# A change to a kernel

A Trainium2 kernel in raw Bass. Each change is traced through the code before it is run; then its result is given, and at the end why.

## The inputs

The reference program's inputs, by name, type and shape:

~~~text
L0_attn_x: float32 [2, 2048, 256]
L0_attn_Wq: float32 [256, 256]
L0_attn_bq: float32 [256]
L0_attn_Wk: float32 [256, 256]
L0_attn_bk: float32 [256]
L0_attn_Wv: float32 [256, 256]
L0_attn_bv: float32 [256]
L0_attn_Wo: float32 [256, 256]
L0_attn_bo: float32 [256]
L0_ffn_gamma_x: float32 [256]
L0_ffn_gamma_slot: float32 [256]
L0_ffn_slot_embeds: float32 [8, 128, 256]
L0_ffn_w1: float32 [256, 1024]
L0_ffn_w2: float32 [1024, 256]
L0_c: float32 [2, 256]
L0_wmod: float32 [256, 1536]
L1_attn_ln_gamma: float32 [256]
L1_attn_ln_beta: float32 [256]
L1_attn_W_in: float32 [256, 1160]
L1_attn_b_in: float32 [1160]
L1_attn_A_log: float32 [8]
L1_attn_D_skip: float32 [8]
L1_attn_dt_bias: float32 [8]
L1_attn_W_out: float32 [512, 256]
L1_attn_b_out: float32 [256]
L1_ffn_gate_w: float32 [16, 256]
L1_ffn_Wg: float32 [16, 512, 256]
L1_ffn_Wu: float32 [16, 512, 256]
L1_ffn_Wd: float32 [16, 256, 512]
L1_ffn_Ws_g: float32 [512, 256]
L1_ffn_Ws_u: float32 [512, 256]
L1_ffn_Ws_d: float32 [256, 512]
L1_c: float32 [2, 256]
L1_wmod: float32 [256, 1536]
~~~

## The kernel

This version passes the check below. Parts that the changes do not touch are left out, as marked.

~~~python
import concourse.bass as bass
from concourse import mybir
from collections import namedtuple
from contextlib import ExitStack
F32 = mybir.dt.float32
BF16 = mybir.dt.bfloat16
I32 = mybir.dt.int32
ALU = mybir.AluOpType
FR = mybir.dt.float32r
ACT = mybir.ActivationFunctionType
AX = mybir.AxisListType.X
P = 128
B, T, C = 2, 2048, 256
# ... lines 14 to 16 left out
GT = 4
GW = GT * P
NG = NTB // GT
# ... lines 20 to 75 left out
def attention(nc, m, w):
    scale = float(C) ** -0.5
    with ExitStack() as ctx:
# ... lines 79 to 131 left out
        names = ("centred normed weighed summed along rowed s_ready top_done lifted nmax_done exp_done t_ready hi_done lo_done "
                 "pv_done rden_done x_done part_done ones_set shaped c_in slots_in fold_in qk_in silu spread_out fold_ps raw_done small_ps "
                 "small_done gated v_high v_low sgn stats stat_chain powed vrow_sum gated_rows stored opened squared clamped "
                 "se_powed gammaed embedded gx_in gx_done row_centred row_normed row_squared row_clamped row_powed row_done").split()
# ... lines 136 to 306 left out
        def _(pe):
# ... lines 308 to 380 left out
            def scores(n):
                p, j = own_q(n)
                it = ROWS[n][1]
                pe.wait_ge(s["lo_done"], at["v", group_of[n], GT // 2 - 1] + 1)
                alone = short[n] and n and short[n - 1]
                if n == 0:
                    pe.wait_ge(s["raw_done"], 3)
                    pe.wait_ge(s["small_done"], 1)
                    pe.wait_ge(s["shaped"], 2)
                if n >= 2 or n and not alone:
                    pe.wait_ge(s["exp_done"], n - 1 if alone else n)
                for g in range(blocks[n]):
                    a, z = columns(n, g)
                    off = skipped(n, g)
                    dst = pS[:, bank[n] + a:bank[n] + z]
                    cols = slice(key(n) * P + a - lead(n), key(n) * P + z - lead(n))
                    for k in range(CH):
                        qt = slice(j * P, (j + 1) * P)
                        if k and g == 0:
                            nm, lo = min(it + 1, 2), max(1 - it, 0) * P
                            nc.tensor.matmul(dst[:, 0:nm * P - off], m.identb[:], m.mask[:, lo + off:2 * P], start=False, stop=False)
                        last = exact_matmul(nc, dst, qh[p % 2][:, k, qt], ql[p % 2][:, k, qt], kh[:, k, cols], kl[:, k, cols],
                                            k == 0, k == CH - 1)
                    last.then_inc(s["s_ready"], 1)
# ... lines 405 to 423 left out
            for n in range(-1, NT):
# ... lines 425 to 431 left out
                if n + 1 < NT:
                    scores(n + 1)
# ... lines 434 to 764 left out
def soft_mixture(nc, m, w):
    with ExitStack() as ctx:
# ... lines 767 to 809 left out
        m.upto, cumT, m.after, m.ones = [placed(n, [P, P], kept + 22 * KB + k * KB // 2) for k, n in enumerate(("upto", "cumT", "after", "ones"))]
# ... lines 811 to 834 left out
        m.last_rows = [uh_[1][:, q % 2] for q in range(PAIRS - 2, PAIRS)]
        m.last_gate, m.last_bout = umod[1][:, GA], ubout[1]
# ... lines 837 to 848 left out
        names = ("stat_chain stat_powed centred normed squared clamped powed xn_done xT_ready xT_high xT_low "
                 "l_ready part_done max_done nmax_done exp_done raw_done top_done t_ready t_copied_a t_copied_d sl_ready rsum_done sl_scaled e_high "
                 "h_ready h_done y_ready y_done ones_done mt_ready rmax_done tops_kept tops_in shifted p_done o_ready "
                 "crs_done x_done w_in x_out x_back st_done small_in mods_in u_bias u_chain u_pow "
                 "u_cent u_h u_st u_mv u_var u_pow2 u_nb u_un u_add u_gate u_x u_last "
                 "win_in winh winl wout_in gates_in wog wogh ones_set shaped bias_in bb_in u0_in "
                 "vectors_in f_exp f_u f_chain f_log f_dA f_cum f_sums f_kept f_turned f_cumT f_out").split()
# ... lines 856 to 907 left out
        def _(sp):
# ... lines 909 to 913 left out
            def state_mods(b):
                sp.dma_start(umod[b][:], m.mod_dram[1][b, SA:GA + 1, :].partition_broadcast(P)).then_inc(s["mods_in"], 16)
                sp.dma_start(ubout[b][:], w["b_out"].partition_broadcast(P)).then_inc(s["mods_in"], 16)
# ... lines 917 to 1039 left out
        def _(dve):
# ... lines 1041 to 1172 left out
            def state_rows(b, q):
                n = b * PAIRS + q
                h = rows_of(b, q)
                dve.wait_ge(s["mods_in"], 32 * (b + 1))
# ... lines 1177 to 1433 left out
        def _(act):
# ... lines 1435 to 1455 left out
            def hidden_high(a, j):
                act.wait_ge(s["h_done"], a * HT + j + 1)
# ... lines 1458 to 1481 left out
            def gelu(b, a, j):
# ... lines 1483 to 1485 left out
                nc.scalar.activation(hid[:, j, :], pL[:, j % 4 * 512:(j % 4 + 1) * 512], ACT.Gelu).then_inc(s["h_done"], 1)
            def weights(b, e):
                act.wait_ge(s["shifted"], b * E + e + 1)
                nc.scalar.activation(raw[e][:], raw[e][:], ACT.Exp).then_inc(s["p_done"], 1)
# ... lines 1490 to 1545 left out
            for b in range(B):
# ... lines 1547 to 1590 left out
                for e in range(early):
                    weights(b, e)
# ... lines 1593 to 1596 left out
                for e in range(early, E):
                    weights(b, e)
# ... lines 1599 to 1620 left out
        def _(pe):
# ... lines 1622 to 1668 left out
            def hidden(b, a, j):
                n = b * SH * HT + a * HT + j
                if a or j >= 4:
                    pe.wait_ge(s["h_done"], n - 3)
# ... lines 1673 to 1682 left out
            def outputs(b, et):
                if et >= 2:
                    pe.wait_ge(s["y_done"], b * E + et - 1)
                of = slice(et % ES * P, (et % ES + 1) * P)
                for j in range(HT):
                    if b:
                        last = nc.tensor.matmul(pO[:, et % 2, 0:C], hid[:, j, of], w2[:, j, :], start=j == 0, stop=j == HT - 1)
                    else:
                        if et % ES == 0:
                            pe.wait_ge(s["xT_low"], part_no["hid", et // ES * HT + j])
                        last = exact_matmul(nc, pO[:, et % 2, 0:C], hid_high[j][:, of], hid_low[:, j, of], w2h[:, j, :], w2l[:, j, :],
                                            j == 0, j == HT - 1)
                last.then_inc(s["y_ready"], 1)
# ... lines 1696 to 1736 left out
            def cumulate(k):
                pe.wait_ge(s["f_dA"], k + 1)
                pe.wait_ge(s["shaped"], 2)
                pe.wait_ge(s["h_done"], B * SH * HT)
# ... lines 1741 to 1750 left out
            for b in range(B):
# ... lines 1752 to 1794 left out
                if b:
                    pe.wait_ge(s["h_done"], b * SH * HT + HT)
                for et in range(ES):
                    outputs(b, et)
# ... lines 1799 to 1806 left out
                if b:
                    pe.wait_ge(s["h_done"], (b + 1) * SH * HT)
                for et in range(ES, E):
                    outputs(b, et)
# ... lines 1811 to 1867 left out
def state_space(nc, m, w):
    with ExitStack() as ctx:
# ... lines 1870 to 1879 left out
        xs, dtx, xw, xD, zr, y = [wide6[:, k] for k in range(6)]
# ... lines 1881 to 1890 left out
        py, pip, pyT = ps("g_py", [P, 512]), ps("g_pip", [P, 1024]), ps("g_pyT", [P, 512])
        pi, pst = pip[:, 0:512], pip[:, 512:1024]
        from_state = pip[:].rearrange("p (a n) -> p a n", n=INNER // 2)[:, 0:4:3, :].rearrange("p a (h d) -> p a h d", d=HD)
        po = pyT[:, 0:C]
        hx = m.hx
        late = slice(NTB + m.decayed, NT)
        NL = (NTB - m.decayed) * HEADS
        neg, cumT = sb("g_neg", [P, HEADS]), m.late_cumT
        f_e, f_u, f_d, f_z, f_l, f_dA, f_cum = [sb("g_f" + n, [P, NL]) for n in ("e", "u", "d", "z", "l", "dA", "cum")]
        by_head = lambda v: v[:].rearrange("p (t h) -> p t h", h=HEADS)
        dt_, wdt_, ecum_, cums_ = [m.cs[:, late, k, :] for k in range(4)]
        gw, minus_gw = sb("h_gw", [P, CH, EX]), sb("h_mgw", [P, CH, EX])
        mv, rs = sb("h_mv", [P, 2, 2]), sb("h_rs", [P, 2, 1])
        mn, sm, ex = sb("h_mn", [P, 2, 1]), sb("h_sm", [P, 2, 1]), sb("h_ex", [P, 2, EX])
        pT, pg, pS = pi[:, 0:CH * P], py[:, 0:EX], pst[:, 0:P]
        f_pc, f_ps, f_pt, f_pT = pst[:, P:P + NL], pst[:, 2 * P:2 * P + NL], pst[:, 3 * P:3 * P + NL], pbt[0:NL, 3 * P:4 * P]
        staged = lambda n: (n + 1) // B * 48
# ... lines 1908 to 1914 stand in the diff
        late_names = "f_exp f_neg f_u f_chain f_log f_dA f_cum f_sums f_kept f_turned f_cumT f_out".split()
        s = {n: sem("g_" + n) for n in names}
        late_s = {n: nc.alloc_semaphore("g_" + n) for n in late_names}
        s |= late_s
        u_in = [sem(f"g_u_in{k}") for k in range(2 * B)]
        cs_in = [sem(f"g_cs_in{b}") for b in range(B)]
        rows_out, kept_out = [], []
        block = ctx.enter_context(nc.Block())
        heads = lambda t: t.rearrange("p (h d) -> p h d", h=HEADS)
        wide = lambda col: col.unsqueeze(2).to_broadcast([P, HEADS, HD])
        halved = lambda t: t.rearrange("p (a h d) -> p a h d", a=2, d=HD)
        by_half = lambda col: col.rearrange("p (a h) -> p a h", a=2).unsqueeze(3).to_broadcast([P, 2, HEADS // 2, HD])
        half_heads = lambda t: t.rearrange("p (h d) -> p h d", d=HD)
        half_wide = lambda col: col.unsqueeze(2).to_broadcast([P, HEADS // 2, HD])
        NJ = NTB * B
        LAST = NJ + 8
        SPLITS = range(24, 30)
        PRIMED = 3
        tile = lambda n: n % B * NTB + n // B
# ... lines 1934 to 1939 stand in the diff
            def products(n):
                b = n % B
                pool.wait_ge(s["xs_copied"], n + 1)
# ... lines 1943 to 1948 stand in the diff
                b = n % B
                if 0 <= n - B < B:
                    pool.wait_ge(s["t2_done"], n - 1)
                pool.wait_ge(s["added"], carried(n - 1))
                nc.gpsimd.tensor_tensor(heads(xD[:, b]), heads(xs[:, b]), wide(dskip[:]), ALU.mult).then_inc(s["xD_done"], 1)
            def add_skip(n):
                b = n % B
                pool.wait_ge(s["xD_done"], n + 1)
                pool.wait_ge(s["t2_done"], n + 1)
                nc.gpsimd.tensor_tensor(y[:, b], y[:, b], xD[:, b], ALU.add).then_inc(s["added"], 1)
            def fade(n):
                b = n % B
                pool.wait_ge(cs_in[b], staged(n))
                pool.wait_ge(s["h_done"], n - 1)
                pool.wait_ge(s["i_ready"], carried(n + 1))
                nc.gpsimd.tensor_tensor(half_heads(H[:, b]), half_heads(H[:, b]), half_wide(et[:, b]), ALU.mult).then_inc(s["hs_done"], 1)
            def gate(n):
                b = n % B
                pool.wait_ge(s["t2_done"], n + 1)
                pool.wait_ge(s["added"], carried(n + 1))
                nc.gpsimd.tensor_tensor(y[:, b], y[:, b], zr[:, b], ALU.mult).then_inc(s["yg_done"], 1)
# ... lines 1970 to 1973 left out
                g = nc.gpsimd
                g.iota(m.bits, pattern=[[1, BITS]], base=0, channel_multiplier=0).then_inc(s["shifts"], 1)
                g.iota(m.io, pattern=[[1, RADIX]], base=0, channel_multiplier=0, allow_small_or_imprecise_dtypes=True)
                g.iota(m.lid, pattern=[[0, 1]], base=0, channel_multiplier=1, allow_small_or_imprecise_dtypes=True)
            nc.clear_and_free_semaphores(m.mixture_sems)
            s.update({n: sem("g_" + n) for n in row_names})
            rows_out.extend(sem(f"g_rows{q}") for q in range(HB))
            kept_out.extend(sem(f"g_kept_out{k}") for k in range(2))
            pool.wait_ge(s["loaded"], 16)
            pool.wait_ge(s["f_chain"], 6)
            products(0)
            skip(0)
            for n in range(LAST):
                if n == 2:
                    constants()
                if n == 16:
# ... lines 1990 to 2002 stand in the diff
        @block.sync
        def _(sp):
            sp.dma_start(neg[:], w["A_log"].partition_broadcast(P)).then_inc(s["a_in"], 16)
            sp.dma_start(dskip[:], w["D_skip"].partition_broadcast(P)).then_inc(s["loaded"], 16)
            def inputs(k):
                cols = slice(k * T // 2, (k + 1) * T // 2)
                for parity in range(2):
                    if k >= 2:
                        sp.wait_ge(m.u_out[parity], 16 * (NTB // 4 * B - (2 if k == 2 else 0)))
                sp.dma_start(m.uT[:, :, cols], m.uT_dram[:, :, cols]).then_inc(u_in[k], 16)
            def stage(n):
                b, t = n % B, tile(n)
                if tile(n) == late.start:
                    sp.wait_ge(s["f_kept"], 1)
                    sp.wait_ge(s["f_out"], 16)
                if n >= B:
                    sp.wait_ge(s["dd_done"], (n - 1) * HEADS)
                    sp.wait_ge(s["t1_done"], carried(n - 1))
                    sp.wait_ge(s["hs_done"], carried(n - 1))
# ... lines 2022 to 2026 left out
            def rows(r):
                sp.wait_ge(s["sc_done"], r + 1)
                late_row = r >= NJ - HB
                sp.dma_start(m.y_dram[:, tile(r), :], m.x[:, tile(r), :]).then_inc(m.kept_late if late_row else kept_out[r // (NJ // 2)], 16)
# ... lines 2031 to 2035 left out
            sp.dma_start(gw[:], w["gate_wT"].rearrange("(h p) n -> p h n", p=P)).then_inc(s["gate_in"], 16)
# ... lines 2037 to 2041 left out
            sp.dma_start(m.mod[:, :, SB:GB + 1, :].rearrange("p b m c -> p b (m c)"),
                         m.mod_dram[1][:, SB:GB + 1, :].rearrange("b m c -> b (m c)").partition_broadcast(P)).then_inc(s["mods_in"], 16)
# ... lines 2044 to 2048 left out
            for n in range(5, LAST):
# ... lines 2050 to 2054 left out
            for q in range(HB):
                sp.wait_ge(rows_out[q], 16 * (NJ // HB - 1))
            sp.wait_ge(kept_out[0], 16 * NJ // 2)
            sp.wait_ge(kept_out[1], 16 * (NJ // 2 - HB))
        @block.scalar
        def _(act):
# ... lines 2061 to 2065 left out
            def evacuate(n):
                b = n % B
                act.wait_ge(s["first_slab"], n)
                act.wait_ge(s["st_ready"], max(n - 1, 0))
                nc.scalar.copy(bc[:, b, 0, 0:STATE], pbc[:, 0:STATE])
                nc.scalar.copy(bc[:, b, 1].rearrange("p (a n) -> p a n", a=2), over(pbc[:, STATE:2 * STATE], 2)).then_inc(s["bc_copied"], 1)
                if is_job(n - 5):
                    weights(n - 5)
                act.wait_ge(s["ip_ready"], n)
                act.wait_ge(s["xD_done"], max(n - 1, 0))
# ... lines 2076 to 2078 left out
                act.wait_ge(s["yg_done"], max(n - 1, 0))
                nc.scalar.activation(zr[:, b], pz[:], ACT.Tanh, scale=0.5).then_inc(s["th_done"], 1)
# ... lines 2081 to 2083 left out
            def gate_bias(n):
                act.wait_ge(s["zr_done"], n)
                act.wait_ge(s["xs_copied"], n)
                nc.scalar.copy(m.pL[:, P:P + 2 * SLAB], m.bias[:, 0:2 * SLAB]).then_inc(s["pz_set"], 1)
            def y_high(n):
                act.wait_ge(s["yT_ready"], n + 1)
                act.wait_ge(s["o_ready"], n)
                nc.scalar.copy(yh[:].rearrange("p k t -> p (k t)"), pyT[:]).then_inc(s["yh_done"], 1)
            def by_state(n):
                act.wait_ge(s["bt_ready"], n + 1)
                act.wait_ge(s["i_ready"], carried(n - 1))
# ... lines 2095 to 2108 left out
            def copy_turned(r):
                act.wait_ge(s["hT_ready"], r + 1)
                nc.scalar.copy(m.hT[:, :, tile(r) * P:(tile(r) + 1) * P],
                               pT.rearrange("p (k t) -> p k t", k=CH)).then_inc(s["hT_copied"], 1)
            def weights(r):
                act.wait_ge(s["mn_done"], r + 1)
                act.wait_ge(s["sc_done"], max(r - 1, 0))
                act.wait_ge(s["bt2_done"], max(r - 1, 0))
                nc.scalar.activation(ex[:, r % 2], pg, ACT.Exp, bias=mn[:, r % 2], scale=-1.0,
                                     accum_out=sm[:, r % 2]).then_inc(s["ex_done"], 1)
            def scores(r):
                act.wait_ge(s["rc_done"], r + 1)
                act.wait_ge(s["s_ready"], max(r // B - 1, 0))
                at = r // B // GT * RX + r % B * EX
                nc.scalar.activation(by_tile[:, r // B % 2, at:at + EX], ex[:, r % 2], ACT.Copy,
                                     scale=sm[:, r % 2]).then_inc(s["bt2_done"], 1)
            def late_exp():
                nc.scalar.activation(by_head(f_e), m.dt[:, late], ACT.Abs).then_inc(s["f_exp"], 1)
                act.wait_ge(s["f_exp"], 1)
                nc.scalar.activation(f_e[:], f_e[:], ACT.Exp, scale=-1.0).then_inc(s["f_exp"], 1)
                act.wait_ge(s["a_in"], 16)
                nc.scalar.activation(neg[:], neg[:], ACT.Exp).then_inc(s["f_neg"], 1)
            def negated_gate():
                act.wait_ge(s["gate_in"], 16)
                nc.scalar.mul(minus_gw[:], gw[:], -1.0).then_inc(s["gate_done"], 1)
            def late_log():
                act.wait_ge(s["f_u"], 1)
                nc.scalar.activation(f_l[:], f_u[:], ACT.Ln).then_inc(s["f_log"], 1)
            def late_sums():
                act.wait_ge(s["f_cum"], 1)
                nc.scalar.activation(ecum_, f_pc.rearrange("p (t h) -> p t h", h=HEADS), ACT.Exp)
                for half in HALVES:
                    nc.scalar.activation(m.etot[half.rows, late], f_pt[half.rows].rearrange("p (t h) -> p t h", h=HEADS)[:, :, half.heads], ACT.Exp)
                act.wait_ge(s["f_chain"], 1)
# ... lines 2143 to 2149 stand in the diff
                    act.wait_ge(s["shared_in"], 48)
                    act.wait_ge(kept_out[0], 16 * NJ // 2)
                    act.wait_ge(s["normed"], NJ // 2)
                c = k % CH
                dst, src = ((m.wgh, m.wg), (m.wuh, m.wu), (m.first_high[0], m.hT))[k // CH]
                nc.scalar.copy(dst[:, c], src[:, c, 0:GW]).then_inc(s["split_high"], 1)
            high(1)
            act.wait_ge(s["zeroed"], 1)
            evacuate(0)
# ... lines 2159 to 2165 stand in the diff
                    scores(n - 5)
                if is_job(n + 1):
                    evacuate(n + 1)
                elif is_job(n - 4):
                    weights(n - 4)
                if is_job(n - 1):
                    y_high(n - 1)
                if is_job(n + 1):
                    by_state(n + 1)
                if n == 0:
                    high(2)
                if is_job(n + 1):
                    decay(n + 1)
                if n == 2:
                    late_sums()
                if n == 1:
                    late_log()
                if n == 2:
                    negated_gate()
                if is_job(n - 3):
# ... lines 2186 to 2195 stand in the diff
            def low(n):
                dve.wait_ge(s["uh_done"], n)
                if n >= 2:
                    dve.wait_ge(s["ip_ready"], n - 2)
                nc.vector.tensor_tensor(ul[:, n % B], turned(n), uh[:, n % B].bitcast(F32),
                                        ALU.subtract).then_inc(s["ul_done"], 1)
            def gates(n):
                dve.wait_ge(s["th_done"], n + 1)
                nc.vector.scalar_tensor_tensor(out=zr[:, n % B], in0=zr[:, n % B], scalar=1.0, in1=pz[:],
                                               op0=ALU.add, op1=ALU.mult).then_inc(s["zr_done"], 1)
            def masked(n):
                dve.wait_ge(s["g_ready"], n + 1)
                nc.vector.tensor_tensor(gm[:, n % B], pbt[:, 2 * P:3 * P], m.upto[:], ALU.mult).then_inc(s["gm_done"], 1)
            def weigh(n):
                dve.wait_ge(s["le_done"], n + 1)
                dve.wait_ge(s["gm_done"], n + 1)
                dve.wait_ge(s["y_ready"], n)
                nc.vector.tensor_tensor(mt, le[:, n % B], over(gm[:, n % B], HEADS), ALU.mult).then_inc(s["m_done"], 1)
            def initial(n):
                b = n % B
                dve.wait_ge(s["i_ready"], carried(n + 1))
                nc.vector.tensor_tensor(halved(y[:, b]), from_state, by_half(cs[:, b, 2]), ALU.mult).then_inc(s["t1_done"], 1)
            def last_residual(i, part):
                tiles = slice(NT - 4 + 2 * i, NT - 2 + 2 * i)
                h, xq = m.last_rows[i], m.x[:, tiles, :]
                if part == 0:
                    nc.vector.tensor_tensor(h, h, over(m.last_bout[:], 2), ALU.add).then_inc(s["last_rows"], 1)
                if part == 1:
                    dve.wait_ge(s["last_rows"], 3 * i + 1)
                    nc.vector.tensor_tensor(h, h, over(m.last_gate, 2), ALU.mult).then_inc(s["last_rows"], 1)
                if part == 2:
                    dve.wait_ge(s["last_rows"], 3 * i + 2)
                    nc.vector.tensor_tensor(xq, xq, h, ALU.add).then_inc(s["last_rows"], 1)
            def y_low(n):
                dve.wait_ge(s["yh_done"], n + 1)
                if n == 0:
                    dve.wait_ge(s["last_rows"], 6)
                nc.vector.tensor_tensor(yl[:].rearrange("p k t -> p (k t)"), pyT[:],
                                        yh[:].rearrange("p k t -> p (k t)").bitcast(F32), ALU.subtract).then_inc(s["yl_done"], 1)
            def update(n):
                b = n % B
                dve.wait_ge(s["st_ready"], n + 1)
                if n < B:
                    nc.vector.tensor_copy(H[:, b], pst[:, 0:INNER // 2]).then_inc(s["h_done"], 1)
                    return
                dve.wait_ge(s["hs_done"], carried(n + 1))
                nc.vector.tensor_tensor(H[:, b], H[:, b], pst[:, 0:INNER // 2], ALU.add).then_inc(s["h_done"], 1)
            def sums(n):
                b = n % B
                dve.wait_ge(s["y_ready"], n + 1)
                if n < B:
                    dve.wait_ge(s["xD_done"], n + 1)
                    dve.wait_ge(s["last_rows"], 3 * n + 3)
                    nc.vector.tensor_tensor(y[:, b], py[:], xD[:, b], ALU.add).then_inc(s["t2_done"], 1)
# ... lines 2250 to 2255 stand in the diff
                dve.wait_ge(s["last_rows"], 6)
                nc.vector.tensor_tensor(xt, xt, po, ALU.add).then_inc(s["x_done"], 1)
                dve.wait_ge(s["x_done"], n + 1)
                nc.vector.bn_stats(m.st[:, tile(n), :], xt).then_inc(s["stats"], 1)
            def variance(r):
                dve.wait_ge(s["stats"], r + 1)
                dve.wait_ge(s["normed"], max(r - 1, 0))
                nc.vector.bn_aggr(mv[:, r % 2], m.st[:, tile(r), :]).then_inc(s["mv_done"], 1)
                dve.wait_ge(s["mv_done"], r + 1)
                nc.vector.tensor_scalar(rs[:, r % 2], mv[:, r % 2, 1:2], LN_EPS, None, ALU.add).then_inc(s["ve_done"], 1)
            def normalise(r):
                row = hx[:, r % HB, 0:C]
                dve.wait_ge(s["mods_in"], 16)
                if r >= HB:
                    dve.wait_ge(rows_out[r % HB], r // HB * 16)
                nc.vector.scalar_tensor_tensor(out=row, in0=m.x[:, tile(r), :], scalar=mv[:, r % 2, 0:1], in1=m.mod[:, r % B, CB, :],
                                               op0=ALU.subtract, op1=ALU.mult).then_inc(s["scaled"], 1)
                dve.wait_ge(s["scaled"], r + 1)
                dve.wait_ge(s["powed"], r + 1)
                nc.vector.scalar_tensor_tensor(out=row, in0=row, scalar=rs[:, r % 2], in1=m.mod[:, r % B, SB, :],
                                               op0=ALU.mult, op1=ALU.add).then_inc(s["normed"], 1)
            def least_logit(r):
                dve.wait_ge(s["lg_ready"], r + 1)
                dve.wait_ge(s["ex_done"], max(r - 1, 0))
                nc.vector.tensor_reduce(mn[:, r % 2], pg, AX, ALU.min).then_inc(s["mn_done"], 1)
            def shares(r):
                dve.wait_ge(s["ex_done"], r + 1)
                nc.vector.reciprocal(sm[:, r % 2], sm[:, r % 2]).then_inc(s["rc_done"], 1)
                dve.wait_ge(s["rc_done"], r + 1)
                nc.vector.tensor_scalar(hx[:, r % HB, C:ROW], ex[:, r % 2], sm[:, r % 2], None, ALU.mult).then_inc(s["sc_done"], 1)
            def keep_scores(u):
                dve.wait_ge(s["s_ready"], u + 1)
                quarter = slice(u // GT * RX, (u // GT + 1) * RX)
                nc.vector.tensor_copy(m.sc[quarter, u % GT * P:(u % GT + 1) * P], pS[quarter, :]).then_inc(s["s_copied"], 1)
# ... lines 2290 to 2332 left out
            def first_gain(f):
                if f == 0:
                    dve.wait_ge(s["shared_in"], 48)
                    dve.wait_ge(s["mods_in"], 16)
                nc.vector.tensor_tensor(m.wd[:, f], m.wd[:, f], m.mod[:, 0, GB, :], ALU.mult)
            def first_hidden(f):
                dve.wait_ge(s["first_gelu"], f + 1)
                dve.wait_ge(s["t2_done"], NJ)
                nc.vector.tensor_tensor(m.shared_hid[:, 0, f], xw[:, f], first[1][f][:], ALU.mult)
# ... lines 2342 to 2345 left out
                nc.vector.tensor_tensor(m.bits, m.base.to_broadcast([P, BITS]), m.bits, ALU.logical_shift_right)
            identq = m.ident[:].rearrange("p (q r) -> p q r", r=RX)
            def same_expert():
                nc.vector.tensor_reduce(m.same[:, 0, :], identq.rearrange("p q r -> p r q"), AX, ALU.add).then_inc(s["groups"], 1)
                dve.wait_ge(s["groups"], 1)
                nc.vector.tensor_copy(m.same[:, 1:GT, :], m.same[:, 0:1, :].to_broadcast([P, GT - 1, RX]))
            def quarters_below():
                nc.vector.memset(m.below[:, 0, :], 0.0)
                nc.vector.tensor_copy(m.below[:, 1, :], identq[:, 0, :]).then_inc(s["below0"], 1)
                dve.wait_ge(s["below0"], 1)
                nc.vector.tensor_tensor(m.below[:, 2, :], m.below[:, 1, :], identq[:, 1, :], ALU.add).then_inc(s["below1"], 1)
                dve.wait_ge(s["below1"], 1)
                nc.vector.tensor_tensor(m.below[:, 3, :], m.below[:, 2, :], identq[:, 2, :], ALU.add)
            low(1)
            gates(0)
            late_ratio()
            for k in range(2):
# ... lines 2363 to 2369 stand in the diff
                    shares(n - 5)
                if n % B and is_job(n - 7):
                    keep_scores((n - 7) // B)
                if is_job(n):
                    weigh(n)
                if is_job(n - 4):
                    least_logit(n - 4)
                if n < PRIMED - 1:
                    gates(n + 1)
                if is_job(n + 2):
                    low(n + 2)
                if n < B:
                    for part in range(3):
                        last_residual(n, part)
                if is_job(n - 3):
                    normalise(n - 3)
                if is_job(n) and n >= B:
                    initial(n)
                if is_job(n - 1):
                    y_low(n - 1)
                if n >= PRIMED - 1 and is_job(n + 1):
# ... lines 2391 to 2397 stand in the diff
                    masked(n + 1)
                if n == 2:
                    late_kept()
                if is_job(n - 1):
                    finish(n - 1)
                if n == 1:
                    late_sizes()
                if n == 6:
                    bit_values()
                if n == 8:
                    same_expert()
                if n == 10:
                    quarters_below()
                if n - SPLITS[0] + 2 in range(FT):
# ... lines 2412 to 2420 stand in the diff
                if is_job(n - 4):
                    logits(n - 4)
                if n % B and is_job(n - 6):
                    by_expert((n - 7) // B)
            def project(n):
                b = n % B
                pe.wait_ge(s["ul_done"], n)
                pe.wait_ge(s["px_set"], n)
                for i in (2, 0, 1):
                    if i == 0:
                        pe.wait_ge(s["pz_set"], n)
                        if n == 1:
                            correlate(0)
                    if i == 1 and is_job(n - 5):
                        logits(n - 5)
                    cols = slice(i * SLAB, (i + 1) * SLAB)
# ... lines 2437 to 2443 left out
            def state_rows(n):
                for k in range(2):
                    last = nc.tensor.transpose(pbt[:, k * P:(k + 1) * P], bc[:, n % B, k, :], m.ident[:])
                last.then_inc(s["bt_ready"], 1)
            def await_bc(n):
                pe.wait_ge(s["bc_copied"], n + 1)
                pe.wait_ge(s["gm_done"], n)
            def correlate(n):
                b = n % B
                pe.wait_ge(s["bt_copied"], n + 1)
                nc.tensor.matmul(pbt[:, 2 * P:3 * P], bcT[:, b, 0, :], bcT[:, b, 1, :], start=True, stop=True).then_inc(s["g_ready"], 1)
            def turn_y(n):
                pe.wait_ge(s["yg_done"], n + 1)
                pe.wait_ge(s["x_done"], n)
                for k in range(INNER // P):
                    last = nc.tensor.transpose(pyT[:, k * P:(k + 1) * P], y[:, n % B, k * P:(k + 1) * P], m.ident[:])
# ... lines 2460 to 2466 stand in the diff
                if n == 3:
                    pe.wait_ge(s["f_kept"], 1)
                for half, dst in zip(HALVES, (pi[:, 0:INNER // 2], pst[:, INNER // 2:INNER])):
                    last = nc.tensor.matmul(dst, bcT[half.rows, b, 1, :], H[half.rows, b], start=True, stop=True)
                last.then_inc(s["i_ready"], 1)
            def states(n):
                b = n % B
                pe.wait_ge(s["xw_done"], n + 1)
                pe.wait_ge(s["t1_done"], carried(n + 1))
                for half in HALVES:
                    last = nc.tensor.matmul(pst[half.rows, 0:INNER // 2], bc[:, b, 0, 0:STATE], xw[:, b, half.cols], start=True, stop=True)
                last.then_inc(s["st_ready"], 1)
            def within(n):
                b = n % B
                pe.wait_ge(s["m_done"], n + 1)
                pe.wait_ge(s["dtx_done"], n + 1)
                pe.wait_ge(s["t2_done"], n)
                pe.wait_ge(s["ex_done"], max(n - 3, 0))
                for h in range(HEADS):
                    for half in HALVES:
                        last = nc.tensor.matmul(py[half.rows, h * HD:(h + 1) * HD], mt[:, h, half.rows], dtx[:, b, h * HD:(h + 1) * HD],
                                                start=True, stop=True)
                last.then_inc(s["y_ready"], 1)
            def outputs(n):
                b = n % B
                pe.wait_ge(s["yl_done"], n + 1)
                for k in range(INNER // P):
                    last = exact_matmul(nc, po, yh[:, k, :], yl[:, k, :], wogh[:, b, k, :], wogl[:, b, k, :],
                                        k == 0, k == INNER // P - 1)
                last.then_inc(s["o_ready"], 1)
            def turn_rows(r):
                pe.wait_ge(s["normed"], r + 1)
                pe.wait_ge(s["hT_copied"], r)
                pe.wait_ge(s["t1_done"], carried(min(r + 4, NJ)))
                for k in range(CH):
                    last = nc.tensor.transpose(pT[:, k * P:(k + 1) * P], hx[:, r % HB, k * P:(k + 1) * P], m.ident[:])
                last.then_inc(s["hT_ready"], 1)
            def logits(r):
                if r == 0:
                    pe.wait_ge(s["gate_done"], 1)
                pe.wait_ge(s["hT_copied"], r + 1)
                pe.wait_ge(s["ex_done"], r)
                pe.wait_ge(s["t2_done"], min(r + 4, NJ))
                for k in range(CH):
                    last = nc.tensor.matmul(pg, m.hT[:, k, tile(r) * P:(tile(r) + 1) * P], minus_gw[:, k, :],
                                            start=k == 0, stop=k == CH - 1)
                last.then_inc(s["lg_ready"], 1)
# ... lines 2514 to 2520 stand in the diff
                pe.wait_ge(s["h_done"], 3)
                nc.tensor.matmul(f_pc, m.upto[:], f_dA[:], start=True, stop=True)
                nc.tensor.matmul(f_ps, m.after[:], f_dA[:], start=True, stop=True)
                nc.tensor.matmul(f_pt, m.ones[:], f_dA[:], start=True, stop=True).then_inc(s["f_cum"], 1)
            def late_turn():
                pe.wait_ge(s["f_kept"], 1)
                nc.tensor.transpose(f_pT, f_cum[:], m.ident[:]).then_inc(s["f_turned"], 1)
            def first_up(f, half):
                if f == 0 and half == 0:
                    pe.wait_ge(s["split_low"], len(SPLITS))
                    pe.wait_ge(s["bc_copied"], NJ)
                    pe.wait_ge(s["zr_done"], NJ)
                    pe.wait_ge(s["xs_copied"], NJ)
                    pe.wait_ge(s["gm_done"], NJ)
                wh, wl = ((m.wgh, m.wgl), (m.wuh, m.wul))[half]
                for c in range(CH):
                    feat = slice(f * P, (f + 1) * P)
                    last = exact_matmul(nc, first[half][f][:], wh[:, c, feat], wl[:, c, feat], m.first_high[0][:, c, :], m.hTr[:, c, 0:GW],
                                        c == 0, c == CH - 1)
                if half:
# ... lines 2541 to 2553 stand in the diff
                    await_bc(n + 1)
# ... lines 2555 to 2564 stand in the diff
                if is_job(n + 1):
                    correlate(n + 1)
                if n == 2:
# ... lines 2568 to 2573 stand in the diff
    act_g, hid, eo = m.act_g, m.hid, m.eo
    hh = [m.hh0, nc.alloc_sbuf_tensor_at("k_hh1", [P, FT, GW], FR, offset=m.hidden_at)]
    hl = nc.alloc_sbuf_tensor_at("k_hl", [P, 2, FT, GW], FR, offset=m.hidden_at + FT * GW * 4)
    pg, pu, po, pT = banks
    s, gathered, w_in, added = m.ks, m.gathered, m.w_in, m.added
    def steps(eng, step):
        for i in range(EX // 2):
            step(i, 0)
            step(i, 1, i == EX // 2 - 1)
    def place(e, t):
        return (0, 2, 1, 3)[t] if e == EX - 1 else t
    def early(i):
        return isinstance(i, int) and i == 0
    def sync(sp):
        for e in range(2, EX):
            sp.wait_ge(s["wl_done"], (e - 1) * 3)
            load_expert(sp, m, w, e)
# ... lines 2591 to 2759 left out
def shared_and_choice(nc, m, w, out):
    with ExitStack() as ctx:
# ... lines 2762 to 2765 left out
        prefix, cand, add, follow = [sb("i_" + n, [P, 1], I32) for n in ("prefix", "cand", "add", "follow")]
# ... lines 2767 to 2787 left out
        names = ("gu_ready gelu_done hid_done o_ready ob_done gain cand cnt total add prefix follow "
                 "above equal sums ranked room0 room picked taken placed0 offset moved placed "
                 "x_high x_low w_ready w_done ul A0 B0 R0 R1 i_ready mk red ix rows_in x_ready dm listed").split()
# ... lines 2791 to 2794 left out
        NJ = NG * B
# ... lines 2796 to 2813 left out
        def pieces(up, down):
            k = 0
            for g in range(NJ):
# ... lines 2817 to 2824 left out
            for quarter in range(GT):
                down(NJ - 1, quarter, k)
                k += 1
        @block.sync
        def _(sp):
            def store(g):
                sp.wait_ge(s["ob_done"], g + 1)
                sp.dma_start(out.rearrange("(t p) c -> p t c", p=P)[:, tiles(g), :], m.xr[g % 2][:]).then_inc(stored, 16)
                if g + 2 < NJ:
# ... lines 2834 to 2848 left out
            for g in range(5, NJ):
# ... lines 2850 to 2867 left out
        def _(act):
# ... lines 2869 to 2875 left out
            for n in range(DONE, NJ * FT):
# ... lines 2877 to 2879 left out
                if n % FT == 0 and n // FT + 1 < NJ:
# ... lines 2881 to 2895 left out
                if n == NJ * FT - 1:
# ... lines 2897 to 2978 left out
        def _(dve):
# ... lines 2980 to 2991 left out
                v.scalar_tensor_tensor(out=add[:], in0=ptotal, scalar=float(CAP), in1=bit, op0=ALU.is_ge, op1=ALU.mult).then_inc(s["add"], 1)
# ... lines 2993 to 3105 left out
            def down(g, t, k):
                side(k)
                if t == 1 and g + 2 < NJ:
# ... lines 3109 to 3116 left out
def program(nc, a, out):
# ... lines 3118 to 3126 left out
    with ExitStack() as ctx:
# ... lines 3128 to 3157 left out
        with ExitStack() as scope:
# ... lines 3159 to 3165 left out
            split = lambda name, shape, offset, dt=FR: nc.alloc_sbuf_tensor_at("ws_" + name, shape, dt, offset=offset)
            m.wgh, m.wuh = split("gh", [P, CH, FE], m.x_at), split("uh", [P, CH, FE], m.x_at + 4 * KB)
            m.wgl, m.wul = split("gl", [P, CH, FE], lows_at), split("ul", [P, CH, FE], lows_at + 4 * KB)
# ... lines 3169 to 3171 left out
            m.hTr = split("hTr", [P, CH, B * T], m.uT_at)
            m.first_high = [split(f"high{k}", [P, CH, GW], m.x_at + (16 + 4 * k) * KB) for k in range(2)]
            m.xr = [split(f"xr{k}", [P, GT, C], m.x_at + (24 + 4 * k) * KB, F32) for k in range(2)]
# ... lines 3175 to 3199 left out
            names = ("t_ready xh_done xl_done wh_done wl_done gu_ready gelu_done hid_done hh_done hl_done o_ready eo_done score_kept "
                     "part_ready part_done gate_ready").split()
# ... lines 3202 to 3238 left out
~~~

## The check

Each version is built for the chip and then run in the instruction-level simulator with its race detector on. The run must end, and the outputs must be finite and agree with the reference within bounds. A version can fail by a data race, a semaphore race, a deadlock, NaN or inf, wrong values, a read of memory that it has not written, or a refusal by the build. The simulator fills memory that was never written with NaN and refuses most reads of bytes that still belong to an earlier tile.

## Change 1, to the kernel above

~~~diff
--- before.py
+++ after.py
@@ -1908,7 +1908,7 @@
         names = ("loaded first_slab px_set pz_set ip_ready bc_copied xs_copied th_done bt_ready bt_copied g_ready gm_done "
                  "zr_done zeroed dd_done le_done m_done dtx_done xw_done xD_done i_ready st_ready y_ready "
                  "t1_done t2_done added hs_done h_done yg_done yT_ready yh_done yl_done o_ready x_done uh_done ul_done "
-                 "gate_in gate_done last_rows a_in mods_in").split()
+                 "gate_in gate_done last_added last_rows a_in mods_in").split()
         row_names = ("stats mv_done ve_done powed scaled normed hT_ready hT_copied "
                      "lg_ready mn_done ex_done rc_done sc_done bt2_done s_ready s_copied shared_in "
                      "split_high split_low gain0 first_ready first_gelu base shifts bits groups same below0 below1 below").split()
@@ -1934,6 +1934,7 @@
         turned = lambda n: m.uT[:, :, tile(n) * P:(tile(n) + 1) * P] if n >= B else m.u0[:, n]
         is_job = lambda n: 0 <= n < NJ
         carried = lambda n: max(n - B, 0)
+        STATES = NJ - B
         first = [[m.pL[:, (2 * h + f) * GW:(2 * h + f + 1) * GW] for f in range(2)] for h in range(2)]
         @block.gpsimd
         def _(pool):
@@ -1943,6 +1944,8 @@
                 pool.wait_ge(cs_in[b], staged(n))
                 pool.wait_ge(s["y_ready"], max(n - 1, 0))
                 nc.gpsimd.tensor_tensor(heads(dtx[:, b]), heads(xs[:, b]), wide(cs[:, b, 0]), ALU.mult).then_inc(s["dtx_done"], 1)
+                if n >= STATES:
+                    return
                 pool.wait_ge(s["st_ready"], max(n - 1, 0))
                 nc.gpsimd.tensor_tensor(heads(xw[:, b]), heads(xs[:, b]), wide(cs[:, b, 1]), ALU.mult).then_inc(s["xw_done"], 1)
             def skip(n):
@@ -1990,13 +1993,13 @@
                     nc.clear_and_free_semaphores(list(late_s.values()))
                 if is_job(n - 2):
                     inverse_root(n - 2)
-                if is_job(n) and n >= B:
+                if B <= n < STATES:
                     fade(n)
                 if is_job(n + 1):
                     products(n + 1)
-                if is_job(n) and n >= B:
+                if B <= n < NJ - 1:
                     add_skip(n)
-                if is_job(n):
+                if n < NJ - 1:
                     gate(n)
                 if is_job(n + 1):
                     skip(n + 1)
@@ -2143,7 +2146,7 @@
                 nc.scalar.activation(f_u[:], f_ps, ACT.Exp).then_inc(s["f_sums"], 1)
             def first_gelu(f):
                 act.wait_ge(s["first_ready"], f + 1)
-                act.wait_ge(s["st_ready"], NJ)
+                act.wait_ge(s["st_ready"], STATES)
                 nc.scalar.activation(xw[:, f], first[0][f][:], ACT.Gelu).then_inc(s["first_gelu"], 1)
             def split_high(k):
                 if k == 0:
@@ -2159,7 +2162,7 @@
             by_state(0)
             late_exp()
             decay(0)
-            for n in range(LAST):
+            for n in range(NJ):
                 if n and is_job(n + 2):
                     high(n + 2)
                 if is_job(n - 5):
@@ -2186,10 +2189,21 @@
                     copy_turned(n - 3)
                 if n in SPLITS:
                     split_high(SPLITS.index(n))
-                if n == NJ + 3:
-                    first_gelu(0)
-                if n == NJ + 4:
-                    first_gelu(1)
+            scores(NJ - 5)
+            copy_turned(NJ - 3)
+            weights(NJ - 4)
+            y_high(NJ - 1)
+            scores(NJ - 4)
+            copy_turned(NJ - 2)
+            weights(NJ - 3)
+            scores(NJ - 3)
+            weights(NJ - 2)
+            copy_turned(NJ - 1)
+            scores(NJ - 2)
+            weights(NJ - 1)
+            first_gelu(0)
+            scores(NJ - 1)
+            first_gelu(1)
         @block.vector
         def _(dve):
             nc.vector.memset(bc[:, :, 0, STATE:P], 0.0).then_inc(s["zeroed"], 1)
@@ -2250,6 +2264,14 @@
                     return
                 dve.wait_ge(s["t1_done"], carried(n + 1))
                 nc.vector.tensor_tensor(y[:, b], py[:], y[:, b], ALU.add).then_inc(s["t2_done"], 1)
+            def last_gate(n):
+                b = n % B
+                dve.wait_ge(s["xD_done"], n + 1)
+                dve.wait_ge(s["t2_done"], n + 1)
+                nc.vector.tensor_tensor(y[:, b], y[:, b], xD[:, b], ALU.add).then_inc(s["last_added"], 1)
+                dve.wait_ge(s["last_added"], 1)
+                dve.wait_ge(s["zr_done"], n + 1)
+                nc.vector.tensor_tensor(y[:, b], y[:, b], zr[:, b], ALU.mult).then_inc(s["yg_done"], 1)
             def finish(n):
                 xt = m.x[:, tile(n), :]
                 dve.wait_ge(s["o_ready"], n + 1)
@@ -2363,7 +2385,7 @@
                 dve.wait_ge(m.u_out[k], 16 * NTB // 4 * B)
             nc.vector.memset(by_tile, 0.0)
             masked(0)
-            for n in range(LAST):
+            for n in range(NJ):
                 if is_job(n - 2):
                     variance(n - 2)
                 if is_job(n - 5):
@@ -2391,7 +2413,10 @@
                     gates(n + 1)
                 if is_job(n):
                     sums(n)
+                if n < STATES:
                     update(n)
+                if n == NJ - 1:
+                    last_gate(n)
                 if n == 3:
                     late_turned()
                 if is_job(n + 1):
@@ -2412,9 +2437,27 @@
                     first_gain(n - SPLITS[0] + 2)
                 if n - 1 in SPLITS:
                     split_low(SPLITS.index(n - 1))
-                if n == NJ + 5:
-                    first_hidden(0)
-                    first_hidden(1)
+            variance(NJ - 2)
+            normalise(NJ - 3)
+            shares(NJ - 5)
+            least_logit(NJ - 4)
+            y_low(NJ - 1)
+            normalise(NJ - 2)
+            finish(NJ - 1)
+            variance(NJ - 1)
+            shares(NJ - 4)
+            keep_scores(NG * GT - 3)
+            least_logit(NJ - 3)
+            normalise(NJ - 1)
+            shares(NJ - 3)
+            least_logit(NJ - 2)
+            shares(NJ - 2)
+            keep_scores(NG * GT - 2)
+            least_logit(NJ - 1)
+            shares(NJ - 1)
+            keep_scores(NG * GT - 1)
+            first_hidden(0)
+            first_hidden(1)
         @block.tensor
         def _(pe):
             def routing(n):
@@ -2460,7 +2503,7 @@
                 last.then_inc(s["yT_ready"], 1)
             def recall(n):
                 b = n % B
-                pe.wait_ge(s["h_done"], n)
+                pe.wait_ge(s["h_done"], min(n, STATES))
                 pe.wait_ge(s["t1_done"], carried(n))
                 pe.wait_ge(s["hT_copied"], max(n - 3, 0))
                 pe.wait_ge(s["s_copied"], max((n - 5) // B, 0))
@@ -2514,7 +2557,8 @@
             def by_expert(u):
                 pe.wait_ge(s["bt2_done"], (u + 1) * B)
                 pe.wait_ge(s["s_copied"], u)
-                pe.wait_ge(s["h_done"], min(B * u + 7, NJ))
+                pe.wait_ge(s["h_done"], min(B * u + 7, STATES))
+                pe.wait_ge(s["t1_done"], carried(min(B * u + 7, NJ)))
                 nc.tensor.transpose(pS, by_tile[:, u % 2, :], m.ident[:]).then_inc(s["s_ready"], 1)
             def late_cumulate():
                 pe.wait_ge(s["f_dA"], 1)
@@ -2541,13 +2585,11 @@
                     last.then_inc(s["first_ready"], 1)
             await_bc(0)
             state_rows(0)
-            for n in range(LAST):
+            for n in range(NJ):
                 if is_job(n + 1):
                     project(n + 1)
                 else:
                     routing(n)
-                if NJ <= n < NJ + 4:
-                    first_up((n - NJ) // 2, (n - NJ) % 2)
                 if n == 3:
                     late_turn()
                 if is_job(n + 1):
@@ -2555,10 +2597,10 @@
                     state_rows(n + 1)
                 if is_job(n - 1):
                     turn_y(n - 1)
-                if is_job(n) and n >= B:
+                if n >= B:
                     recall(n)
-                if is_job(n):
-                    within(n)
+                within(n)
+                if n < STATES:
                     states(n)
                 if is_job(n - 3):
                     turn_rows(n - 3)
@@ -2568,6 +2610,20 @@
                     late_cumulate()
                 if is_job(n - 1):
                     outputs(n - 1)
+            routing(NJ)
+            turn_rows(NJ - 3)
+            first_up(0, 0)
+            turn_y(NJ - 1)
+            first_up(0, 1)
+            outputs(NJ - 1)
+            turn_rows(NJ - 2)
+            routing(NJ + 1)
+            first_up(1, 0)
+            first_up(1, 1)
+            routing(NJ + 2)
+            turn_rows(NJ - 1)
+            for n in range(NJ + 3, LAST):
+                routing(n)
 def experts(nc, m, w, out, banks, shared_stored):
     NTOK = B * CAP // P
     xe, score, xh, xl, wf, wh, wl = m.xe, m.score, m.xh, m.xl, m.wf, m.wh, m.wl
~~~

### Trace

1. Hunks in order.
 - `last_added` joins `names`: one more semaphore.
 - `STATES = NJ - B`.
 - Pool `products` returns before `xw` for n >= STATES.
 - Pool loop: `fade` for 2..STATES-1, `add_skip` for 2..NJ-2, `gate` for 0..NJ-2.
 - `first_gelu` waits `st_ready` STATES.
 - Scalar loop is cut to NJ and its tail is unrolled.
 - New DVE `last_gate` touches `y`, `xD`, `zr`, `last_added`, `yg_done`.
 - DVE loop is cut to NJ, `update` is limited, `last_gate(NJ-1)` is added, and the tail is unrolled.
 - PE `recall` and `by_expert` waits change (`h_done`, `t1_done`; bank `pst`).
 - PE loop is cut, `states` is limited, and the tail is unrolled with `first_up` interleaved.

2. Numbers. `names` index `m.x` by `tile(n)`, with T = 2048, P = 128, so NTB = 16, B = 2, NJ = 32, LAST = 40, STATES = 30, NG = 4. The line that defines NTB is left out; 16 is T/P and agrees with `tile(n)`.

3. Does any wait on a reduced counter ask for too much?
 - `xw_done` and `st_ready` reach 30. `states(n)` waits `xw_done` n+1, at most 30. `evacuate(31)` waits `st_ready` 30. `products(29)` waits 28.
 - `hs_done` reaches 28. `update(29)` waits carried(30) = 28, and `stage(31)` waits carried(30) = 28.
 - `h_done` reaches 30. `fade(29)` waits 28, `recall` min(n, 30), `by_expert` at most 30.
 - `added` reaches 29. `gate(30)` waits carried(31) = 29, `skip(31)` carried(30) = 28.
 Lines 2022-2026, 2076-2078, 2081-2083 and 2095-2108 are left out; no printed wait exceeds its total.

4. Is the recurrence still fed? `recall(30)` reads `H[:, 0]` as left by `update(28)` and `recall(31)` reads `H[:, 1]` from `update(29)`; both wait `h_done` 30. `states(30)` and `states(31)` would feed tiles 32 and 33, which do not exist. First trips are untouched: n = 0 and 1 take the copy branch of `update`. Middle trip n = 15: `fade(15)` waits `h_done` 14, `update(15)` waits `hs_done` 14. The values are complete.

5. Bank `pst`: the vanished `update` used to order PE writes after DVE reads. `recall(31)` follows `by_expert(12)` (in `routing(31)`), and waits `s_copied` (31-5)//2 = 13, so `keep_scores(12)` has read. It also waits `t1_done` 29, so `initial(30)` has read. `by_expert(12)` waits `h_done` 30 and `t1_done` carried(31) = 29. `by_expert(13)` waits `t1_done` carried(32) = 30, so `initial(31)` is out. The new `t1_done` line replaces what `h_done` 31 and 32 implied.

6. Two engines now increment `yg_done`: Pool `gate(0..30)` and DVE `last_gate(31)`. Could `turn_y(30)`, waiting 31, be met by 30 Pool increments and the DVE one? `last_gate` waits `t2_done` 32, from `sums(31)`, which waits `y_ready` 32, from `within(31)`. PE issues `within(31)` after `turn_y(30)` in iteration 31, so the wait for 31 has already passed, with only Pool counts available. The last Scalar use, `evacuate(31)`, waits 30. Is that wait ordered too? `within(31)` needs `m_done` 32, whose chain passes `gm_done` 32, `g_ready` 32 and `bt_copied` 32, from `by_state(31)` behind `evacuate(31)` on the scalar queue. Moreover `last_gate` waits `zr_done` 32, and `gates(31)` waits `th_done` 32, whose activation follows the `yg_done` wait. That closes the semaphore race.

7. `last_gate` data. `xD[:, 1]` is written by `skip(31)`; the wait `xD_done` 32 covers it. `y[:, 1]` comes from `sums(31)`, covered by `t2_done` 32. The add and multiply are on the same engine, and the Trainium skill's Vector page warns that the drain does not make such a read safe; `last_added` 1 supplies the wait. `zr_done` 32 covers `gates(31)`. Pool's tenth-hour gate of the same slot, `gate(29)`, precedes `gate(30)`, already complete by step 6. Operands are SBUF tensors over all partitions, legal on DVE. `turn_y(31)` waits 32, hence the final product.

8. Does `last_gate(31)` before `finish(30)` lock up? `skip(31)` sits in Pool iteration 30 after `gate(30)`, which needs `t2_done` 31 from `sums(30)`, issued a DVE iteration earlier. `finish(30)` needs `outputs(30)`, which needs `y_low(30)`, already before `sums(31)`. No cycle.

9. Tail completeness. Loops end with `variance(29)`, `shares(26)`, `least_logit(27)`, `normalise(28)`, `keep_scores(12)`, `scores(26)`, `weights(27)`, `copy_turned(28)`, `turn_rows(28)`, `logits(27)`. The tails then give variance 30, 31; normalise 29, 30, 31; shares 27..31; least_logit 28..31; keep 13, 14, 15; scores 27..31; weights 28..31; copy_turned 29..31; turn_rows 29..31; routing 32..39. Routing supplies logits 28..31 and by_expert 13 (n=33), 14 (35), 15 (37). Nothing is lost or doubled.

10. Tail by hand for deadlock.
 - PE `logits(28)` needs `hT_copied` 29, `ex_done` 28, `t2_done` 32: all from the loops.
 - DVE `normalise(29)` needs `powed` 30 from Pool, then PE `turn_rows(29)`, Scalar `copy_turned(29)`.
 - `least_logit(28)` releases `weights(28)`; `y_high(31)` follows; DVE `y_low(31)` follows; PE `outputs(31)` follows.
 - `normalise(30)` releases `turn_rows(30)`, `copy_turned(30)`. `logits(29)` has `ex_done` 29. `by_expert(13)` needs `bt2_done` 28, from `scores(27)` after `shares(27)`.
 - `keep_scores(13)`, `least_logit(29)`, `weights(29)`, `logits(30)` with `ex_done` 30; `normalise(31)`, `turn_rows(31)`; `shares(29)`, `scores(29)`; `least_logit(30)`, `weights(30)`, `copy_turned(31)`, `logits(31)`; `by_expert(14)` on `bt2_done` 30.
 - `least_logit(31)`, `weights(31)`, `shares(31)`, `first_gelu(0)`, `scores(31)`, `by_expert(15)` on 32, `keep_scores(15)`.
 Every edge points backwards.

11. Slots: `variance(31)` overwrites `mv[:, 1]` after `normed` 30. `normalise(30)` now precedes `shares(28)`; it waits `rows_out[30 % HB]`, fed by `sc_done` 31-HB. Only 28 shares precede it, so HB must be at least 3; HB is defined in left-out lines. `NJ // HB` suggests a divisor of 32 such as 4 or 8. The old loop has `normalise(n-3)` after `shares(n-5)`, which would admit HB = 2, so this is not closed absolutely.

12. `first_up` and `xw`. `first_up(0, 0)` keeps its waits on `bc_copied`, `zr_done`, `xs_copied`, `gm_done` at 32 before writing `pL` banks. `turn_y` and `outputs` between use `pyT`, another tensor. `first_gelu` writes `xw` after `st_ready` 30, the last reader `states(29)`; `products(30)` and `products(31)` no longer write it.

13. Semaphore room: one extra of the 256 on the core (the Trainium skill's overview), of which some are reserved. The total in use cannot be formed from the printed lines.

14. Weighing: the riskiest new access is `last_gate`'s increment of `yg_done` beside Pool's, closed by `t2_done` 32 behind `within(31)` behind `turn_y(30)`. Left over are HB and the semaphore total, both unprinted. The forecast is a pass.

Verdict before the run: it passes the check (chance of passing: 83 in 100).

### Result

The version passed the check. It also gave the right result on a Trainium2 chip.

## Why change 1 passed

A near version deadlocked:

~~~text
DeadlockException: Deadlock detected!
simulate(): machine quiescent with 33 timeline(s) still parked — deadlock:
  core 0 I-10918: parked on SemWait { wait: SyncWait { sync_type: semaphore, id: 174, ant_name: Some("g_ve_done"), wait_mode: sem_ge_imm, wait_value: Some(32), wait_reg: None }, receive_overhead_ns: 35 }
  core 0 I-11236: parked on SemWait { wait: SyncWait { sync_type: semaphore, id: 184, ant_name: Some("g_sc_done"), wait_mode: sem_ge_imm, wait_value: Some(28), wait_reg: None }, receive_overhead_ns: 0 }
[cut]
~~~

From that version to this one:

~~~diff
--- before.py
+++ after.py
@@ -2440,7 +2440,7 @@
             variance(NJ - 2)
             normalise(NJ - 3)
-            y_low(NJ - 1)
             shares(NJ - 5)
             least_logit(NJ - 4)
+            y_low(NJ - 1)
             normalise(NJ - 2)
             finish(NJ - 1)
~~~

The place most easily broken is the DVE tail's order around `y_low(NJ - 1)`. It waits `yh_done` 32, which only the scalar tail's `y_high(NJ - 1)` gives. Ahead of that on the scalar queue stand `scores(NJ - 5)`, `copy_turned(NJ - 3)` and `weights(NJ - 4)`. The first waits `rc_done` 28, incremented by DVE `shares(27)`; the last waits `mn_done` 29, from DVE `least_logit(28)`. In this version `shares(NJ - 5)` and `least_logit(NJ - 4)` precede `y_low(NJ - 1)`, and `normalise(NJ - 3)` has already let `copy_turned(29)` proceed. Their own inputs come from earlier work: `ex_done` 28 from the loop's `weights(27)`, and `lg_ready` 29 from `routing(NJ)`, ahead of `turn_y(NJ - 1)` on the PE queue.

The near version put `y_low(31)` first. DVE then waited for `y_high(31)`, which sat behind `scores(27)`, which waited for `shares(27)`, behind `y_low(31)`. The message agrees: `g_sc_done` 28 is the count `shares(27)` would bring (the waiter is likely `rows(27)`), and `g_ve_done` 32 needs `variance(31)`, behind the blocked DVE; its waiter is likely in left-out Pool lines. The message, as cut here, does not show the DVE and scalar ends, so the cycle is read from the code. The rule comes from the code, with in-order ACT and DVE queues from the skill pages.

The trace in hindsight. The forecast was right. Step 10 decided it, but only in part: it ties `y_high(31)` and `y_low(31)` to `least_logit(28)` through `weights(28)`, and names "`scores(27)` after `shares(27)`" only for `by_expert(13)`. It never says that `scores(27)` heads the scalar queue before `y_high(31)`, the edge behind the near version's deadlock. Step 14 put the risk on `yg_done` instead; steps 6 and 8 close that soundly.

False: step 2, "`names` index `m.x` by `tile(n)`"; `names` lists semaphores, and `finish` and `normalise` index `m.x`. Step 4's "tiles 32 and 33" are jobs 32 and 33, since `tile(32)` would be 16; its conclusion stands. The other numbers recount.

Steps 2, 11 and 13 rested on unprinted values. The pass settles that HB and the semaphore total allow this version.

To carry over. When a loop's tail is unrolled by hand on several in-order queues, list for each wait everything queued ahead of its producer on the producer's engine, and check that none of it needs an instruction placed later on the waiting engine.
